# A change to a kernel

A Trainium2 kernel in Tile for eight cores. Each change is traced through the code before it is run; then its result is given, and at the end why.

## The inputs

From the reference program:

~~~python
kernel_name = 'mk_seq_preln_d1_jaxref_r4_cc7249'
~~~

The reference program's inputs, by name, type and shape, before any split over the cores:

~~~text
L0_attn_x: bfloat16 [16, 512, 256]
L0_attn_Wq: bfloat16 [256, 256]
L0_attn_bq: bfloat16 [256]
L0_attn_Wk: bfloat16 [256, 256]
L0_attn_bk: bfloat16 [256]
L0_attn_Wv: bfloat16 [256, 256]
L0_attn_bv: bfloat16 [256]
L0_attn_Wo: bfloat16 [256, 256]
L0_ffn_router_w: bfloat16 [8, 256]
L0_ffn_router_b: bfloat16 [8]
L0_ffn_temperature: bfloat16 [1]
L0_ffn_wg: bfloat16 [8, 256, 512]
L0_ffn_wp: bfloat16 [8, 256, 512]
L0_ffn_wo: bfloat16 [8, 512, 256]
~~~

## The kernel

This version passes the check below.

~~~python
from concourse import mybir
from concourse.masks import make_identity
FP = mybir.dt.float32
BF = mybir.dt.bfloat16
U32 = mybir.dt.uint32
A = mybir.ActivationFunctionType
O = mybir.AluOpType
X = mybir.AxisListType.X
CAP = 192
def input_shard_spec():
    return {"L0_attn_x": (("core_a", "core_b", "hbm"), None, None)}
def kernel(tc, ins, outs):
    nc = tc.nc
    v, s, g_, pe = nc.vector, nc.scalar, nc.gpsimd, nc.tensor
    x = ins["L0_attn_x"]
    out = outs[0]
    ALL = [list(range(8))]
    with tc.sbuf_pool(name="const", bufs=1) as cp, tc.sbuf_pool(name="work", bufs=2) as wp_, \
            tc.psum_pool(name="pm", bufs=2) as pm:
        xs = cp.tile([128, 8, 256], BF, name="xs")
        wn = {}
        for nm in ("k", "q"):
            wn[nm] = cp.tile([128, 2, 256], BF, name="wn" + nm)
        def ldx(b):
            nc.sync.dma_start(out=xs[:, 4 * b:4 * b + 4, :], in_=x[b].rearrange("(c p) e -> p c e", p=128))
        ldx(0)
        for nm in ("k", "q"):
            s.dma_start(out=wn[nm][:], in_=ins["L0_attn_W" + nm][:, :].rearrange("(c p) e -> p c e", p=128))
        wv_n = cp.tile([128, 2, 256], BF, name="wvn")
        s.dma_start(out=wv_n[:], in_=ins["L0_attn_Wv"][:, :].rearrange("(c p) e -> p c e", p=128))
        bqk = {}
        for nm in ("q", "k"):
            t = cp.tile([128, 4], BF, name=f"b{nm}")
            g_.memset(t[:], 0.0)
            src = ins["L0_attn_b" + nm][:].rearrange("(g i d) -> i d g", g=4, i=4)
            for i in range(4):
                nc.sync.dma_start(out=t[32 * i:32 * i + 16, :], in_=src[i])
            bqk[nm] = t
        bv = cp.tile([128, 256], BF, name="bv")
        s.dma_start(out=bv[:], in_=ins["L0_attn_bv"][:].partition_broadcast(128))
        ldx(1)
        wo_n = cp.tile([128, 2, 256], BF, name="won")
        nc.sync.dma_start(out=wo_n[:], in_=ins["L0_attn_Wo"][:, :].rearrange("(c p) e -> p c e", p=128))
        rb = cp.tile([128, 8], BF, name="rb")
        nc.sync.dma_start(out=rb[:], in_=ins["L0_ffn_router_b"][:].partition_broadcast(128))
        tmp = cp.tile([128, 1], BF, name="tmp")
        nc.sync.dma_start(out=tmp[:], in_=ins["L0_ffn_temperature"][:].partition_broadcast(128))
        rw_n = cp.tile([8, 256], BF, name="rwn")
        nc.sync.dma_start(out=rw_n[:], in_=ins["L0_ffn_router_w"][:, :])
        xrT = []
        for b in range(2):
            t = cp.tile([128, 2, 512], BF, name=f"xrT{b}")
            nc.sync.dma_start_transpose(out=t[:], in_=x[b])
            xrT.append(t)
        wg = cp.tile([128, 8, 2, 512], BF, name="wg")
        wpp = cp.tile([128, 8, 2, 512], BF, name="wpp")
        wo = cp.tile([128, 8, 4, 256], BF, name="wo")
        for e in range(8):
            nc.sync.dma_start(out=wg[:, e], in_=ins["L0_ffn_wg"][e].rearrange("(c p) f -> p c f", p=128))
            nc.sync.dma_start(out=wpp[:, e], in_=ins["L0_ffn_wp"][e].rearrange("(c p) f -> p c f", p=128))
            nc.sync.dma_start(out=wo[:, e], in_=ins["L0_ffn_wo"][e].rearrange("(c p) f -> p c f", p=128))
        ident = cp.tile([128, 128], BF, name="ident")
        make_identity(nc, ident[:])
        halfc = cp.tile([128, 4], FP, name="halfc")
        g_.memset(halfc[:], -0.5)
        ind = cp.tile([128, 4], FP, name="ind")
        sel4 = ident[:].rearrange("p (a b) -> p a b", a=4)
        for r in (16, 17, 18):
            v.tensor_reduce(ind[:, r - 16:r - 15], sel4[:, :, r], X, O.add)
        augq = cp.tile([128, 512], BF, name="augq")
        augk = cp.tile([128, 512], BF, name="augk")
        g_.memset(augq[:], 0.0)
        g_.memset(augk[:], 0.0)
        v.tensor_copy(augq[:, 0:1], ind[:, 0:1])
        v.tensor_copy(augq[:, 511:512], ind[:, 1:2])
        v.tensor_scalar(augk[:], augk[:], ind[:, 2:3], None, O.add)
        v.tensor_scalar(augk[:, 511:512], ind[:, 0:1], -4.0e9, ind[:, 2:3], O.mult, O.add)
        v.tensor_scalar(augk[:, 0:1], ind[:, 1:2], -4.0e9, ind[:, 2:3], O.mult, O.add)
        aug = {"q": augq, "k": augk}
        bqkf = {}
        for nm in ("q", "k"):
            t = cp.tile([128, 4], FP, name=f"bf{nm}")
            g_.tensor_copy(t[:], bqk[nm][:])
            bqkf[nm] = t
        identf = cp.tile([128, 128], FP, name="identf")
        g_.tensor_copy(identf[:], ident[:])
        ones = cp.tile([128, 128], FP, name="ones")
        g_.memset(ones[:], 1.0)
        onesb = cp.tile([128, 128], BF, name="onesb")
        g_.memset(onesb[:], 1.0)
        io8i = cp.tile([128, 8], mybir.dt.int32, name="io8i")
        g_.iota(io8i[:], pattern=[[1, 8]], base=0, channel_multiplier=0)
        io8 = cp.tile([128, 8], FP, name="io8")
        g_.tensor_copy(io8[:], io8i[:])
        triu = cp.tile([128, 128], BF, name="triu")
        g_.memset(triu[:], 1.0)
        g_.affine_select(out=triu[:], in_=triu[:], pattern=[[1, 128]], base=0, channel_multiplier=-1, compare_op=O.is_gt, fill=0.0)
        ioci = cp.tile([128, CAP], mybir.dt.int32, name="ioci")
        g_.iota(ioci[:], pattern=[[1, CAP]], base=0, channel_multiplier=0)
        ioc = cp.tile([128, CAP], BF, name="ioc")
        g_.tensor_copy(ioc[:], ioci[:])
        invT = cp.tile([128, 1], FP, name="invT")
        sumrw = cp.tile([128, 8], FP, name="sumrw")
        rwT = cp.tile([128, 2, 8], BF, name="rwT")
        woT = cp.tile([128, 2, 272], BF, name="woT")
        wvT = cp.tile([128, 2, 256], BF, name="wvT")
        wT = {}
        for nm in ("k", "q"):
            wT[nm] = cp.tile([128, 2, 16, 32], BF, name="wT" + nm)
            g_.memset(wT[nm][:], 0.0)
        def mm(shape, dt=FP, nm="mm"):
            return pm.tile(list(shape), dt, name=nm, tag="mm")
        def prep_qk(nm, eng):
            pt = mm([128, 2, 256], BF)
            for c in range(2):
                for f in range(2):
                    pe.transpose(pt[:, c, 128 * f:128 * f + 128], wn[nm][:, f, 128 * c:128 * c + 128], ident[:])
            src = pt[:].rearrange("p c (h d) -> p c h d", h=16)
            (s.copy if eng is s else v.tensor_copy)(wT[nm][:, :, :, 0:16], src)
        def prep_v():
            pt = mm([128, 2, 256], BF)
            for c in range(2):
                for f in range(2):
                    pe.transpose(pt[:, c, 128 * f:128 * f + 128], wv_n[:, f, 128 * c:128 * c + 128], ident[:])
            s.copy(wvT[:], pt[:])
        def prep_o():
            pt = mm([128, 2, 256], BF)
            for c in range(2):
                for f in range(2):
                    pe.transpose(pt[:, c, 128 * f:128 * f + 128], wo_n[:, f, 128 * c:128 * c + 128], ident[:])
            v.tensor_copy(woT[:, :, 0:256], pt[:])
            ptr = mm([128, 2, 8], BF)
            for c in range(2):
                pe.transpose(ptr[:, c, :], rw_n[:, 128 * c:128 * c + 128], ident[0:8, 0:8])
            v.tensor_copy(rwT[:], ptr[:])
        def prep_r():
            pM = mm([128, 3, 8])
            for c in range(2):
                for f in range(2):
                    pe.matmul(pM[:, c, :], wo_n[:, f, 128 * c:128 * c + 128], rwT[:, f, :], start=f == 0, stop=f == 1)
            for f in range(2):
                pe.matmul(pM[:, 2, :], onesb[:], rwT[:, f, :], start=f == 0, stop=f == 1)
            mh = wp_.tile([128, 2, 8], FP, name="mh")
            v.tensor_copy(woT[:, :, 256:264], pM[:, 0:2, :])
            v.tensor_copy(mh[:], woT[:, :, 256:264])
            v.tensor_tensor(woT[:, :, 264:272], pM[:, 0:2, :], mh[:], O.subtract)
            v.tensor_copy(sumrw[:], pM[:, 2, :])
            v.tensor_scalar(invT[:], tmp[:], 0.1, None, O.max)
            v.reciprocal(invT[:], invT[:])
        def lnstats(src):
            st = wp_.tile([128, 4, 6], FP, name="st")
            mv = wp_.tile([128, 4, 2], FP, name="mv")
            rs = wp_.tile([128, 4], FP, name="rs")
            for c in range(4):
                v.bn_stats(st[:, c, :], src[:, c, :])
                v.bn_aggr(mv[:, c, :], st[:, c, :])
            g_.tensor_scalar(rs[:], mv[:, :, 1], 1e-5, None, O.add)
            g_.tensor_tensor(rs[:], rs[:], halfc[:], O.pow)
            return mv, rs
        def lnapply(src, dst, mv, rs, eng):
            for c in range(4):
                eng.tensor_scalar(dst[:, c, :], src[:, c, :], mv[:, c, 0:1], rs[:, c:c + 1], O.subtract, O.mult)
        def tr_tok(src, dst, copy):
            pt = mm([128, 2, 512], BF)
            for e in range(2):
                for c in range(4):
                    pe.transpose(pt[:, e, 128 * c:128 * c + 128], src[:, c, 128 * e:128 * e + 128], ident[:])
            copy(dst[:], pt[:])
        ap_cm = tc.sbuf_pool(name="att", bufs=1)
        ap_ = ap_cm.__enter__()
        qT, kT, vA, xT1 = [], [], [], []
        for b in range(2):
            qT.append(ap_.tile([128, 4, 512], BF, name=f"qt{b}"))
            kT.append(ap_.tile([128, 4, 512], BF, name=f"kt{b}"))
            va = ap_.tile([128, 4, 16, 17], BF, name=f"va{b}")
            g_.memset(va[:, :, :, 16:17], 1.0)
            vA.append(va)
            xT1.append(ap_.tile([128, 2, 512], BF, name=f"xT{b}"))
        def ln1(b, eng):
            xn = ap_.tile([128, 4, 256], BF, name="xn", bufs=1)
            src = xs[:, 4 * b:4 * b + 4]
            lnapply(src, xn, *lnstats(src), eng)
            return xn
        def qk(b, gi, nm):
            dst = qT[b] if nm == "q" else kT[b]
            ps = mm([128, 512])
            for c in range(2):
                pe.matmul(ps[:], wT[nm][:, c, 4 * gi:4 * gi + 4, :].rearrange("p a b -> p (a b)"), xT1[b][:, c, :], start=c == 0, stop=c == 1)
            v.scalar_tensor_tensor(dst[:, gi, :], ps[:], bqkf[nm][:, gi:gi + 1], aug[nm][:], O.add, O.add)
        def vproj(b, t2):
            ps = mm([128, 2, 256])
            for t in range(2):
                for c in range(2):
                    pe.matmul(ps[:, t, :], xT1[b][:, c, 128 * (2 * t2 + t):128 * (2 * t2 + t) + 128], wvT[:, c, :], start=c == 0, stop=c == 1)
            v.tensor_tensor(vA[b][:, 2 * t2:2 * t2 + 2, :, 0:16], ps[:].rearrange("p t (h d) -> p t h d", h=16),
                            bv[:].rearrange("p (h d) -> p h d", h=16).unsqueeze(1).to_broadcast([128, 2, 16, 16]), O.add)
        mine = [cp.tile([128, 1024], BF, name=f"mine{b}") for b in range(2)]
        rcp = cp.tile([128, 2, 4, 2, 8], FP, name="rcp")
        attk = [cp.tile([128, 4, 256], BF, name=f"attk{b}") for b in range(2)]
        def scores(u):
            b, gi, kc = u
            tiles = []
            for pr in range(2):
                ps = psc.tile([128, 2, 512], FP, name="ps", tag="ps")
                tiles.append(ps)
                for j in range(2):
                    r = 32 * (2 * pr + j)
                    pe.matmul(ps[:, j, :], kT[b][r:r + 32, gi, 128 * kc:128 * kc + 128], qT[b][r:r + 32, gi, :],
                              start=True, stop=True, tile_position=(r, 0))
            return tiles
        def exps(tiles):
            out_ = []
            for ps in tiles:
                p = ap_.tile([128, 2, 512], BF, name="p", bufs=15)
                s.activation(p[:], ps[:], A.Exp, scale=0.25)
                out_.append(p)
            return out_
        def pv(b, gi, pr, pts):
            po = mm([128, 4, 2, 17])
            for j in range(2):
                for t in range(4):
                    for k in range(4):
                        pe.matmul(po[:, t, j, :], pts[k][pr][:, j, 128 * t:128 * t + 128], vA[b][:, k, 4 * gi + 2 * pr + j, :],
                                  start=k == 0, stop=k == 3)
            rc = rcp[:, b, gi, pr, :].rearrange("p (t i) -> p t i", t=4)
            v.reciprocal(rc, po[:, :, :, 16])
            h = 4 * gi + 2 * pr
            v.tensor_tensor(attk[b][:, :, 16 * h:16 * h + 32].rearrange("p t (i d) -> p t i d", i=2), po[:, :, :, 0:16],
                            rc.unsqueeze(3).to_broadcast([128, 4, 2, 16]), O.mult)
        def wt(nm, shape=(128, 4, 8), dt=FP):
            return wp_.tile(list(shape), dt, name=nm)
        def b4(a):
            return a.unsqueeze(2).to_broadcast([128, 4, 8])
        def b8(a):
            return a.unsqueeze(1).to_broadcast([128, 4, 8])
        res = [None, None]
        def after(b, tail):
            ev = s.copy if tail else v.tensor_copy
            st = {}
            def s_att():
                st["aT"] = wp_.tile([128, 2, 512], BF, name="aT", bufs=1)
                tr_tok(attk[b], st["aT"], ev)
                st["x1"] = wp_.tile([128, 4, 256], FP, name="x1")
                st["L"] = wt("L")
            def s_wo(t):
                def go():
                    ps = mm([128, 272])
                    for c in range(2):
                        pe.matmul(ps[:], st["aT"][:, c, 128 * t:128 * t + 128], woT[:, c, :], start=c == 0, stop=False)
                    for c in range(2):
                        pe.matmul(ps[:, 256:264], xrT[b][:, c, 128 * t:128 * t + 128], rwT[:, c, :], start=False, stop=c == 1)
                    v.tensor_tensor(st["x1"][:, t, :], ps[:, 0:256], xs[:, 4 * b + t, :], O.add)
                    v.tensor_reduce(st["L"][:, t, :], ps[:, 256:272].rearrange("p (a e) -> p e a", a=2), X, O.add)
                return go
            def s_ln():
                mv, rs = lnstats(st["x1"])
                st["xn"] = wp_.tile([128, 4, 256], BF, name="xn2")
                L = st["L"]
                t1 = wt("t1")
                v.tensor_tensor(t1[:], b4(mv[:, :, 0]), b8(sumrw[:]), O.mult)
                v.tensor_tensor(L[:], L[:], t1[:], O.subtract)
                v.tensor_tensor(L[:], L[:], b4(rs[:]), O.mult)
                v.tensor_tensor(L[:], L[:], b8(rb[:]), O.add)
                rm = wt("rm", (128, 4))
                v.tensor_reduce(rm[:], L[:], X, O.max)
                v.tensor_tensor(L[:], L[:], b4(rm[:]), O.subtract)
                lnapply(st["x1"], st["xn"], mv, rs, v if tail else g_)
            def s_c1():
                pt = mm([32, 128])
                pe.transpose(pt[:], st["L"][:].rearrange("p a b -> p (a b)"), identf[:])
                st["cm"] = wt("cm", (32, 1))
                v.tensor_reduce(st["cm"][:], pt[:], X, O.max)
            def s_c2():
                pt1 = mm([1, 32])
                pe.transpose(pt1[:], st["cm"][:], identf[0:32, 0:32])
                st["cm1"] = wt("cm1", (1, 8))
                v.tensor_reduce(st["cm1"][:], pt1[:].rearrange("p (a b) -> p b a", a=4), X, O.max)
            def s_c3():
                pcm = mm([128, 8])
                pe.matmul(pcm[:], ones[0:1, :], st["cm1"][:], start=True, stop=True)
                L = st["L"]
                v.tensor_tensor(L[:], L[:], b8(pcm[:]), O.subtract)
                st["K"] = wt("K")
                s.activation(st["K"][:], L[:], A.Exp, scale=invT[:])
                st["r"] = wt("rsk", (128, 4))
                st["c"] = wt("csk", (128, 8))
                st["G"] = wt("G")
            def s_acc():
                st["acc"] = wp_.tile([128, 4, 256], FP, name="acc")
                g_.tensor_tensor(st["acc"][:], st["x1"][:], st["xn"][:], O.add)
            def s_it(it):
                def go():
                    K, r, c, G = st["K"], st["r"], st["c"], st["G"]
                    if it:
                        v.tensor_tensor(G[:], K[:], b8(c[:]), O.mult)
                    v.tensor_reduce(r[:], (G if it else K)[:], X, O.add)
                    v.reciprocal(r[:], r[:])
                    pc = mm([128, 8])
                    for t in range(4):
                        pe.matmul(pc[:], r[:, t:t + 1].to_broadcast([128, 128]), K[:, t, :], start=t == 0, stop=t == 3)
                    v.reciprocal(c[:], pc[:])
                return go
            def s_top():
                K, r, c, G = st["K"], st["r"], st["c"], st["G"]
                v.tensor_tensor(G[:], K[:], b8(c[:]), O.mult)
                v.tensor_tensor(G[:], G[:], b4(r[:]), O.mult)
                m8 = wt("m8")
                ix = wt("ix", dt=U32)
                for t in range(4):
                    v.max(m8[:, t, :], G[:, t, :])
                    v.max_index(ix[:, t, :], m8[:, t, :], G[:, t, :])
                ixf = wt("ixf", (128, 4, 2))
                v.tensor_copy(ixf[:], ix[:, :, 0:2])
                o1 = wt("o1")
                m = wt("m", dt=BF)
                v.tensor_tensor(o1[:], b8(io8[:]), b4(ixf[:, :, 0]), O.is_equal)
                v.tensor_tensor(m[:], b8(io8[:]), b4(ixf[:, :, 1]), O.is_equal)
                v.tensor_tensor(m[:], o1[:], m[:], O.add)
                st["m"] = m
                pr = mm([128, 4, 8])
                pe.matmul(pr[:], triu[:], m[:], start=True, stop=False)
                for d in range(1, 4):
                    pe.matmul(pr[:, d:4, :], onesb[:], m[:, 0:4 - d, :], start=False, stop=d == 3)
                rk = wt("rk")
                v.scalar_tensor_tensor(rk[:], pr[:], 1.0, m[:], O.add, O.mult)
                v.tensor_scalar(rk[:], rk[:], -1.0, None, O.add)
                oh = wp_.tile([128, 4, 8, CAP], BF, name="oh")
                for e in range(8):
                    for t in range(4):
                        v.tensor_scalar(oh[:, t, e, :], ioc[:], rk[:, t, e:e + 1], None, O.is_equal)
                q = wt("q", (128, 4))
                v.tensor_reduce(q[:], G[:], X, O.add)
                v.tensor_scalar(q[:], q[:], 1e-8, 1e-8, O.add, O.mult)
                v.tensor_tensor(q[:], q[:], m8[:, :, 0], O.add)
                v.tensor_tensor(q[:], q[:], m8[:, :, 1], O.add)
                v.reciprocal(q[:], q[:])
                v.tensor_tensor(G[:], G[:], m[:], O.mult)
                gw = wt("gw", dt=BF)
                v.tensor_tensor(gw[:], G[:], b4(q[:]), O.mult)
                res[b] = (st["xn"], st["acc"], gw, oh)
            return [s_att] + [s_wo(t) for t in range(4)] + [s_ln, s_c1, s_c2, s_c3, s_acc] + [s_it(i) for i in range(3)] + [s_top]
        xn = ln1(0, v)
        prep_qk("k", s)
        prep_qk("q", s)
        tr_tok(xn, xT1[0], v.tensor_copy)
        qk(0, 0, "k")
        qk(0, 0, "q")
        units = [(b, gi, kc) for b in range(2) for gi in range(4) for kc in range(4)]
        bg = {}
        def at(n, f):
            bg.setdefault(n, []).append(f)
        at(0, prep_v)
        at(0, lambda: vproj(0, 0))
        at(1, lambda: vproj(0, 1))
        for gi in (1, 2, 3):
            at(4 * gi - 3, lambda gi=gi: qk(0, gi, "k"))
            at(4 * gi - 2, lambda gi=gi: qk(0, gi, "q"))
        xnb = []
        at(0, lambda: xnb.append(ln1(1, g_)))
        at(6, lambda: tr_tok(xnb[0], xT1[1], v.tensor_copy))
        at(7, prep_o)
        at(8, prep_r)
        at(10, lambda: vproj(1, 0))
        at(11, lambda: vproj(1, 1))
        at(11, lambda: qk(1, 0, "k"))
        at(12, lambda: qk(1, 0, "q"))
        for gi in (1, 2, 3):
            at(4 * gi + 9, lambda gi=gi: qk(1, gi, "k"))
            at(4 * gi + 10, lambda gi=gi: qk(1, gi, "q"))
        for n, f in enumerate(after(0, False)):
            at(18 + n, f)
        EN = {mybir.EngineType.PE, mybir.EngineType.Activation}
        psc_cm = tc.psum_pool(name="psc", bufs=3)
        psc = psc_cm.__enter__()
        with tc.manual_schedule(engines=EN):
            pend = scores(units[0])
            pts = {}
            for n, u in enumerate(units):
                nxt = scores(units[n + 1]) if n + 1 < len(units) else None
                pts.setdefault(n // 4, []).append(exps(pend))
                if n >= 4 and n % 4 < 2:
                    m = n // 4 - 1
                    pv(m // 4, m % 4, n % 4, pts[m])
                for f in bg.get(n, []):
                    f()
                pend = nxt
            for pr in range(2):
                pv(1, 3, pr, pts[7])
        psc_cm.__exit__(None, None, None)
        ap_cm.__exit__(None, None, None)
        tp_cm = tc.sbuf_pool(name="tail", bufs=1, reuse_waits="tile")
        tp_ = tp_cm.__enter__()
        every = [tp_.tile([128, 8, 1024], BF, name=f"every{b}") for b in range(2)]
        pt_cm = tc.psum_pool(name="ptl", bufs=6, reuse_waits="tile")
        ptl = pt_cm.__enter__()
        def tm(shape, dt=FP):
            return ptl.tile(list(shape), dt, name="tm", tag="tm")
        def sparse(b, xn, acc, gw, oh):
            ohf = oh[:].rearrange("p t e s -> p t (e s)")
            gsp = mm([128, 12, 2])
            for T in range(12):
                for t in range(4):
                    e0 = 2 * (T // 3)
                    pe.matmul(gsp[:, T, :], ohf[:, t, 128 * T:128 * T + 128], gw[:, t, e0:e0 + 2], start=t == 0, stop=t == 3)
            gs = tp_.tile([128, 12, 2], FP, name="gs")
            v.tensor_copy(gs[:], gsp[:])
            ohT = tp_.tile([128, 12, 512], BF, name="ohT", bufs=1)
            Y = tp_.tile([128, 12, 256], BF, name="Y", bufs=1)
            for ep in range(4):
                H = []
                for e in (2 * ep, 2 * ep + 1):
                    pgt = mm([128, 2, CAP])
                    for d in range(2):
                        for t in range(4):
                            pe.matmul(pgt[:, d, :], xn[:, t, 128 * d:128 * d + 128], oh[:, t, e, :], start=t == 0, stop=t == 3)
                    xg = tp_.tile([128, 2, CAP], BF, name="xg", bufs=3)
                    s.copy(xg[:], pgt[:])
                    h = tp_.tile([128, 4, CAP], BF, name="h", bufs=3)
                    H.append(h)
                    for f2 in range(2):
                        pg = tm([128, 2, CAP])
                        pp = tm([128, 2, CAP])
                        for f in range(2):
                            for w, dst in ((wg, pg), (wpp, pp)):
                                for c in range(2):
                                    pe.matmul(dst[:, f, :], w[:, e, c, 128 * (2 * f2 + f):128 * (2 * f2 + f) + 128], xg[:, c, :], start=c == 0, stop=c == 1)
                        rg = tp_.tile([128, 2, CAP], BF, name="rg", bufs=3)
                        s.activation(rg[:], pg[:], A.Relu)
                        v.tensor_tensor(h[:, 2 * f2:2 * f2 + 2, :], pp[:], rg[:], O.mult)
                for half in range(2):
                    pT = mm([128, 2, 512], BF) if half else mm([128, 512], BF)
                    tiles = (3 * ep + 1, 3 * ep + 2) if half else (3 * ep,)
                    for k, T in enumerate(tiles):
                        for t in range(4):
                            o = pT[:, k, 128 * t:128 * t + 128] if half else pT[:, 128 * t:128 * t + 128]
                            pe.transpose(o, ohf[:, t, 128 * T:128 * T + 128], ident[:])
                    (v.tensor_copy)(ohT[:, tiles[0]:tiles[-1] + 1, :], pT[:] if half else pT[:].unsqueeze(1))
                y0 = tm([128, 256])
                y1 = tm([128, 256])
                y2 = tm([128, 256])
                for f in range(4):
                    pe.matmul(y0[:], H[0][:, f, 0:128], wo[:, 2 * ep, f, :], start=f == 0, stop=f == 3)
                for f in range(4):
                    pe.matmul(y1[0:64, :], H[0][:, f, 128:192], wo[:, 2 * ep, f, :], start=f == 0, stop=f == 3, tile_position=(0, 0))
                    pe.matmul(y1[64:128, :], H[1][:, f, 0:64], wo[:, 2 * ep + 1, f, :], start=f == 0, stop=f == 3, tile_position=(0, 64))
                for f in range(4):
                    pe.matmul(y2[:], H[1][:, f, 64:192], wo[:, 2 * ep + 1, f, :], start=f == 0, stop=f == 3)
                T = 3 * ep
                s.mul(Y[:, T, :], y0[:], gs[:, T, 0:1])
                s.mul(Y[0:64, T + 1, :], y1[0:64, :], gs[0:64, T + 1, 0:1])
                s.mul(Y[64:128, T + 1, :], y1[64:128, :], gs[64:128, T + 1, 1:2])
                s.mul(Y[:, T + 2, :], y2[:], gs[:, T + 2, 1:2])
            for t in range(4):
                po = tm([128, 256])
                for T in range(12):
                    pe.matmul(po[:], ohT[:, T, 128 * t:128 * t + 128], Y[:, T, :], start=T == 0, stop=T == 11)
                v.tensor_tensor(mine[b][:].rearrange("p (t d) -> p t d", t=4)[:, t, :], po[:], acc[:, t, :], O.add)
        def send(b):
            with tc.collective(replica_groups=ALL, shared_outs=[every[b][:]], sems=1) as cc:
                (recv,) = cc.sems
                cc.remote_dma_broadcast_einops(every[b][:], mine[b][:], remote_sem=recv, repeat="R p f -> S p R f")
                cc.wait_inc(recv, 16, acquire=[every[b][:]])
            for r in range(8):
                nc.sync.dma_start(out=out[2 * r + b].rearrange("(t p) d -> p t d", p=128),
                                  in_=every[b][:, r, :].rearrange("p (t d) -> p t d", t=4))
        for f in after(1, True):
            f()
        for b in range(2):
            sparse(b, *res[b])
        send(0)
        send(1)
        pt_cm.__exit__(None, None, None)
        tp_cm.__exit__(None, None, None)
~~~

## The check

Each version is built for the chip and then run in the instruction-level simulator with its race detector on. The run must end, and the outputs must be finite and agree with the reference within bounds. A version can fail by a data race, a semaphore race, a deadlock, NaN or inf, wrong values, a read of memory that it has not written, or a refusal by the build. The simulator fills memory that was never written with NaN and refuses most reads of bytes that still belong to an earlier tile. Tile gives a tile its slot at its first write; tiles of one tag take their slots in the order in which the code first writes them, while other ready work may be reordered; a deadlock over slots is found when the kernel is built.

## Change 1, to the kernel above

~~~diff
--- before.py
+++ after.py
@@ -242,20 +242,27 @@
                 tr_tok(attk[b], st["aT"], ev)
                 st["x1"] = wp_.tile([128, 4, 256], FP, name="x1")
                 st["L"] = wt("L")
-            def s_wo(t):
+                st["st"] = wt("st", (128, 4, 6))
+                st["mv"] = wt("mv", (128, 4, 2))
+                st["rs"] = wt("rs", (128, 4))
+                st["xn"] = wp_.tile([128, 4, 256], BF, name="xn2")
+            def s_wo(ts):
                 def go():
-                    ps = mm([128, 272])
-                    for c in range(2):
-                        pe.matmul(ps[:], st["aT"][:, c, 128 * t:128 * t + 128], woT[:, c, :], start=c == 0, stop=False)
-                    for c in range(2):
-                        pe.matmul(ps[:, 256:264], xrT[b][:, c, 128 * t:128 * t + 128], rwT[:, c, :], start=False, stop=c == 1)
-                    v.tensor_tensor(st["x1"][:, t, :], ps[:, 0:256], xs[:, 4 * b + t, :], O.add)
-                    v.tensor_reduce(st["L"][:, t, :], ps[:, 256:272].rearrange("p (a e) -> p e a", a=2), X, O.add)
+                    for t in ts:
+                        ps = mm([128, 272])
+                        for c in range(2):
+                            pe.matmul(ps[:], st["aT"][:, c, 128 * t:128 * t + 128], woT[:, c, :], start=c == 0, stop=False)
+                        for c in range(2):
+                            pe.matmul(ps[:, 256:264], xrT[b][:, c, 128 * t:128 * t + 128], rwT[:, c, :], start=False, stop=c == 1)
+                        v.tensor_tensor(st["x1"][:, t, :], ps[:, 0:256], xs[:, 4 * b + t, :], O.add)
+                        v.tensor_reduce(st["L"][:, t, :], ps[:, 256:272].rearrange("p (a e) -> p e a", a=2), X, O.add)
+                        v.bn_stats(st["st"][:, t, :], st["x1"][:, t, :])
+                        v.bn_aggr(st["mv"][:, t, :], st["st"][:, t, :])
                 return go
             def s_ln():
-                mv, rs = lnstats(st["x1"])
-                st["xn"] = wp_.tile([128, 4, 256], BF, name="xn2")
-                L = st["L"]
+                mv, rs, L = st["mv"], st["rs"], st["L"]
+                g_.tensor_scalar(rs[:], mv[:, :, 1], 1e-5, None, O.add)
+                g_.tensor_tensor(rs[:], rs[:], halfc[:], O.pow)
                 t1 = wt("t1")
                 v.tensor_tensor(t1[:], b4(mv[:, :, 0]), b8(sumrw[:]), O.mult)
                 v.tensor_tensor(L[:], L[:], t1[:], O.subtract)
@@ -264,20 +271,17 @@
                 rm = wt("rm", (128, 4))
                 v.tensor_reduce(rm[:], L[:], X, O.max)
                 v.tensor_tensor(L[:], L[:], b4(rm[:]), O.subtract)
-                lnapply(st["x1"], st["xn"], mv, rs, v if tail else g_)
+                lnapply(st["x1"], st["xn"], mv, rs, g_)
+                g_.tensor_tensor(st["x1"][:], st["x1"][:], st["xn"][:], O.add)
             def s_c1():
-                pt = mm([32, 128])
-                pe.transpose(pt[:], st["L"][:].rearrange("p a b -> p (a b)"), identf[:])
-                st["cm"] = wt("cm", (32, 1))
-                v.tensor_reduce(st["cm"][:], pt[:], X, O.max)
+                pt = mm([8, 4, 128])
+                for t in range(4):
+                    pe.transpose(pt[:, t, :], st["L"][:, t, :], identf[:])
+                st["cm"] = wt("cm", (8, 1))
+                v.tensor_reduce(st["cm"][:], pt[:].rearrange("p a b -> p (a b)"), X, O.max)
             def s_c2():
-                pt1 = mm([1, 32])
-                pe.transpose(pt1[:], st["cm"][:], identf[0:32, 0:32])
-                st["cm1"] = wt("cm1", (1, 8))
-                v.tensor_reduce(st["cm1"][:], pt1[:].rearrange("p (a b) -> p b a", a=4), X, O.max)
-            def s_c3():
                 pcm = mm([128, 8])
-                pe.matmul(pcm[:], ones[0:1, :], st["cm1"][:], start=True, stop=True)
+                pe.matmul(pcm[:], st["cm"][:].to_broadcast([8, 128]), identf[0:8, 0:8], start=True, stop=True)
                 L = st["L"]
                 v.tensor_tensor(L[:], L[:], b8(pcm[:]), O.subtract)
                 st["K"] = wt("K")
@@ -285,29 +289,33 @@
                 st["r"] = wt("rsk", (128, 4))
                 st["c"] = wt("csk", (128, 8))
                 st["G"] = wt("G")
-            def s_acc():
-                st["acc"] = wp_.tile([128, 4, 256], FP, name="acc")
-                g_.tensor_tensor(st["acc"][:], st["x1"][:], st["xn"][:], O.add)
+                st["R"] = wt("R", dt=BF)
+                v.tensor_reduce(st["r"][:], st["K"][:], X, O.add)
+                v.reciprocal(st["r"][:], st["r"][:])
+                v.tensor_tensor(st["R"][:], st["K"][:], b4(st["r"][:]), O.mult)
             def s_it(it):
                 def go():
                     K, r, c, G = st["K"], st["r"], st["c"], st["G"]
-                    if it:
-                        v.tensor_tensor(G[:], K[:], b8(c[:]), O.mult)
-                    v.tensor_reduce(r[:], (G if it else K)[:], X, O.add)
-                    v.reciprocal(r[:], r[:])
                     pc = mm([128, 8])
                     for t in range(4):
-                        pe.matmul(pc[:], r[:, t:t + 1].to_broadcast([128, 128]), K[:, t, :], start=t == 0, stop=t == 3)
+                        pe.matmul(pc[:], onesb[:], st["R"][:, t, :], start=t == 0, stop=t == 3)
                     v.reciprocal(c[:], pc[:])
+                    v.tensor_tensor(G[:], K[:], b8(c[:]), O.mult)
+                    if it < 2:
+                        v.tensor_reduce(r[:], G[:], X, O.add)
+                        v.reciprocal(r[:], r[:])
+                        v.tensor_tensor(st["R"][:], K[:], b4(r[:]), O.mult)
+                    else:
+                        s_m()
                 return go
-            def s_top():
-                K, r, c, G = st["K"], st["r"], st["c"], st["G"]
-                v.tensor_tensor(G[:], K[:], b8(c[:]), O.mult)
+            def s_m():
+                r, G = st["r"], st["G"]
                 v.tensor_tensor(G[:], G[:], b4(r[:]), O.mult)
                 m8 = wt("m8")
                 ix = wt("ix", dt=U32)
                 for t in range(4):
                     v.max(m8[:, t, :], G[:, t, :])
+                for t in range(4):
                     v.max_index(ix[:, t, :], m8[:, t, :], G[:, t, :])
                 ixf = wt("ixf", (128, 4, 2))
                 v.tensor_copy(ixf[:], ix[:, :, 0:2])
@@ -316,7 +324,10 @@
                 v.tensor_tensor(o1[:], b8(io8[:]), b4(ixf[:, :, 0]), O.is_equal)
                 v.tensor_tensor(m[:], b8(io8[:]), b4(ixf[:, :, 1]), O.is_equal)
                 v.tensor_tensor(m[:], o1[:], m[:], O.add)
-                st["m"] = m
+                st["m"], st["m8"] = m, m8
+                st["oh"] = [wp_.tile([128, 4, 2, CAP], BF, name=f"oh{k}") for k in range(4)]
+            def s_top():
+                G, m, m8 = st["G"], st["m"], st["m8"]
                 pr = mm([128, 4, 8])
                 pe.matmul(pr[:], triu[:], m[:], start=True, stop=False)
                 for d in range(1, 4):
@@ -324,10 +335,8 @@
                 rk = wt("rk")
                 v.scalar_tensor_tensor(rk[:], pr[:], 1.0, m[:], O.add, O.mult)
                 v.tensor_scalar(rk[:], rk[:], -1.0, None, O.add)
-                oh = wp_.tile([128, 4, 8, CAP], BF, name="oh")
-                for e in range(8):
-                    for t in range(4):
-                        v.tensor_scalar(oh[:, t, e, :], ioc[:], rk[:, t, e:e + 1], None, O.is_equal)
+                st["rk"] = rk
+                s_oh(0)()
                 q = wt("q", (128, 4))
                 v.tensor_reduce(q[:], G[:], X, O.add)
                 v.tensor_scalar(q[:], q[:], 1e-8, 1e-8, O.add, O.mult)
@@ -337,8 +346,14 @@
                 v.tensor_tensor(G[:], G[:], m[:], O.mult)
                 gw = wt("gw", dt=BF)
                 v.tensor_tensor(gw[:], G[:], b4(q[:]), O.mult)
-                res[b] = (st["xn"], st["acc"], gw, oh)
-            return [s_att] + [s_wo(t) for t in range(4)] + [s_ln, s_c1, s_c2, s_c3, s_acc] + [s_it(i) for i in range(3)] + [s_top]
+                res[b] = (st["xn"], st["x1"], gw, st["oh"])
+            def s_oh(k):
+                def go():
+                    for e in range(2):
+                        for t in range(4):
+                            v.tensor_scalar(st["oh"][k][:, t, e, :], ioc[:], st["rk"][:, t, 2 * k + e:2 * k + e + 1], None, O.is_equal)
+                return go
+            return [s_att, s_wo((0, 1)), s_wo((2, 3)), s_ln, s_c1, s_c2] + [s_it(i) for i in range(3)] + [s_top] + [s_oh(k) for k in (1, 2, 3)]
         xn = ln1(0, v)
         prep_qk("k", s)
         prep_qk("q", s)
@@ -369,7 +384,7 @@
             at(4 * gi + 10, lambda gi=gi: qk(1, gi, "q"))
         for n, f in enumerate(after(0, False)):
             at(18 + n, f)
-        EN = {mybir.EngineType.PE, mybir.EngineType.Activation}
+        EN = {mybir.EngineType.PE, mybir.EngineType.Activation, mybir.EngineType.DVE}
         psc_cm = tc.psum_pool(name="psc", bufs=3)
         psc = psc_cm.__enter__()
         with tc.manual_schedule(engines=EN):
@@ -395,66 +410,93 @@
         ptl = pt_cm.__enter__()
         def tm(shape, dt=FP):
             return ptl.tile(list(shape), dt, name="tm", tag="tm")
-        def sparse(b, xn, acc, gw, oh):
-            ohf = oh[:].rearrange("p t e s -> p t (e s)")
-            gsp = mm([128, 12, 2])
-            for T in range(12):
-                for t in range(4):
-                    e0 = 2 * (T // 3)
-                    pe.matmul(gsp[:, T, :], ohf[:, t, 128 * T:128 * T + 128], gw[:, t, e0:e0 + 2], start=t == 0, stop=t == 3)
-            gs = tp_.tile([128, 12, 2], FP, name="gs")
-            v.tensor_copy(gs[:], gsp[:])
-            ohT = tp_.tile([128, 12, 512], BF, name="ohT", bufs=1)
+        def sparse(b):
+            xn, acc, gw, oh = res[b]
+            gs = tp_.tile([128, 12, 2], FP, name="gs", bufs=2)
+            ohT = tp_.tile([128, 12, 512], BF, name="ohT", bufs=2)
             Y = tp_.tile([128, 12, 256], BF, name="Y", bufs=1)
+            xg, H = {}, {}
+            ohf = [o[:].rearrange("p t e s -> p t (e s)") for o in oh]
+            def gates():
+                gsp = mm([128, 12, 2])
+                for T in range(12):
+                    k = T // 3
+                    for t in range(4):
+                        pe.matmul(gsp[:, T, :], ohf[k][:, t, 128 * (T % 3):128 * (T % 3) + 128], gw[:, t, 2 * k:2 * k + 2], start=t == 0, stop=t == 3)
+                return lambda: v.tensor_copy(gs[:], gsp[:])
+            def gather(e):
+                pgt = tm([128, 2, CAP])
+                for d in range(2):
+                    for t in range(4):
+                        pe.matmul(pgt[:, d, :], xn[:, t, 128 * d:128 * d + 128], oh[e // 2][:, t, e % 2, :], start=t == 0, stop=t == 3)
+                xg[e] = tp_.tile([128, 2, CAP], BF, name="xg", bufs=3)
+                H[e] = tp_.tile([128, 4, CAP], BF, name="h", bufs=4)
+                return lambda: s.copy(xg[e][:], pgt[:])
+            def gp(e, f2):
+                pg = tm([128, 2, CAP])
+                pp = tm([128, 2, CAP])
+                for w, dst in ((wg, pg), (wpp, pp)):
+                    for f in range(2):
+                        for c in range(2):
+                            pe.matmul(dst[:, f, :], w[:, e, c, 128 * (2 * f2 + f):128 * (2 * f2 + f) + 128], xg[e][:, c, :], start=c == 0, stop=c == 1)
+                def ev():
+                    rg = tp_.tile([128, 2, CAP], BF, name="rg", bufs=3)
+                    s.activation(rg[:], pg[:], A.Relu)
+                    v.tensor_tensor(H[e][:, 2 * f2:2 * f2 + 2, :], pp[:], rg[:], O.mult)
+                return ev
+            def trans(ep, half):
+                tiles = (3 * ep + 1, 3 * ep + 2) if half else (3 * ep,)
+                pT = mm([128, len(tiles), 512], BF)
+                for k, T in enumerate(tiles):
+                    for t in range(4):
+                        pe.transpose(pT[:, k, 128 * t:128 * t + 128], ohf[ep][:, t, 128 * (T % 3):128 * (T % 3) + 128], ident[:])
+                return lambda: v.tensor_copy(ohT[:, tiles[0]:tiles[-1] + 1, :], pT[:])
+            def yy(ep):
+                y0, y1, y2 = tm([128, 256]), tm([128, 256]), tm([128, 256])
+                H0, H1 = H[2 * ep], H[2 * ep + 1]
+                for f in range(4):
+                    pe.matmul(y0[:], H0[:, f, 0:128], wo[:, 2 * ep, f, :], start=f == 0, stop=f == 3)
+                for f in range(4):
+                    pe.matmul(y1[0:64, :], H0[:, f, 128:192], wo[:, 2 * ep, f, :], start=f == 0, stop=f == 3, tile_position=(0, 0))
+                    pe.matmul(y1[64:128, :], H1[:, f, 0:64], wo[:, 2 * ep + 1, f, :], start=f == 0, stop=f == 3, tile_position=(0, 64))
+                for f in range(4):
+                    pe.matmul(y2[:], H1[:, f, 64:192], wo[:, 2 * ep + 1, f, :], start=f == 0, stop=f == 3)
+                def ev():
+                    T = 3 * ep
+                    s.mul(Y[:, T, :], y0[:], gs[:, T, 0:1])
+                    s.mul(Y[0:64, T + 1, :], y1[0:64, :], gs[0:64, T + 1, 0:1])
+                    s.mul(Y[64:128, T + 1, :], y1[64:128, :], gs[64:128, T + 1, 1:2])
+                    s.mul(Y[:, T + 2, :], y2[:], gs[:, T + 2, 1:2])
+                return ev
+            PO = {}
+            def comb(t, last):
+                if not last:
+                    PO[t] = tm([128, 256])
+                po = PO[t]
+                for T in range(9, 12) if last else range(9):
+                    pe.matmul(po[:], ohT[:, T, 128 * t:128 * t + 128], Y[:, T, :], start=T == 0, stop=T == 11)
+                if not last:
+                    return None
+                return lambda: v.tensor_tensor(mine[b][:].rearrange("p (t d) -> p t d", t=4)[:, t, :], po[:], acc[:, t, :], O.add)
+            seq = [lambda: gather(0), lambda: gather(1), gates]
             for ep in range(4):
-                H = []
                 for e in (2 * ep, 2 * ep + 1):
-                    pgt = mm([128, 2, CAP])
-                    for d in range(2):
-                        for t in range(4):
-                            pe.matmul(pgt[:, d, :], xn[:, t, 128 * d:128 * d + 128], oh[:, t, e, :], start=t == 0, stop=t == 3)
-                    xg = tp_.tile([128, 2, CAP], BF, name="xg", bufs=3)
-                    s.copy(xg[:], pgt[:])
-                    h = tp_.tile([128, 4, CAP], BF, name="h", bufs=3)
-                    H.append(h)
-                    for f2 in range(2):
-                        pg = tm([128, 2, CAP])
-                        pp = tm([128, 2, CAP])
-                        for f in range(2):
-                            for w, dst in ((wg, pg), (wpp, pp)):
-                                for c in range(2):
-                                    pe.matmul(dst[:, f, :], w[:, e, c, 128 * (2 * f2 + f):128 * (2 * f2 + f) + 128], xg[:, c, :], start=c == 0, stop=c == 1)
-                        rg = tp_.tile([128, 2, CAP], BF, name="rg", bufs=3)
-                        s.activation(rg[:], pg[:], A.Relu)
-                        v.tensor_tensor(h[:, 2 * f2:2 * f2 + 2, :], pp[:], rg[:], O.mult)
-                for half in range(2):
-                    pT = mm([128, 2, 512], BF) if half else mm([128, 512], BF)
-                    tiles = (3 * ep + 1, 3 * ep + 2) if half else (3 * ep,)
-                    for k, T in enumerate(tiles):
-                        for t in range(4):
-                            o = pT[:, k, 128 * t:128 * t + 128] if half else pT[:, 128 * t:128 * t + 128]
-                            pe.transpose(o, ohf[:, t, 128 * T:128 * T + 128], ident[:])
-                    (v.tensor_copy)(ohT[:, tiles[0]:tiles[-1] + 1, :], pT[:] if half else pT[:].unsqueeze(1))
-                y0 = tm([128, 256])
-                y1 = tm([128, 256])
-                y2 = tm([128, 256])
-                for f in range(4):
-                    pe.matmul(y0[:], H[0][:, f, 0:128], wo[:, 2 * ep, f, :], start=f == 0, stop=f == 3)
-                for f in range(4):
-                    pe.matmul(y1[0:64, :], H[0][:, f, 128:192], wo[:, 2 * ep, f, :], start=f == 0, stop=f == 3, tile_position=(0, 0))
-                    pe.matmul(y1[64:128, :], H[1][:, f, 0:64], wo[:, 2 * ep + 1, f, :], start=f == 0, stop=f == 3, tile_position=(0, 64))
-                for f in range(4):
-                    pe.matmul(y2[:], H[1][:, f, 64:192], wo[:, 2 * ep + 1, f, :], start=f == 0, stop=f == 3)
-                T = 3 * ep
-                s.mul(Y[:, T, :], y0[:], gs[:, T, 0:1])
-                s.mul(Y[0:64, T + 1, :], y1[0:64, :], gs[0:64, T + 1, 0:1])
-                s.mul(Y[64:128, T + 1, :], y1[64:128, :], gs[64:128, T + 1, 1:2])
-                s.mul(Y[:, T + 2, :], y2[:], gs[:, T + 2, 1:2])
-            for t in range(4):
-                po = tm([128, 256])
-                for T in range(12):
-                    pe.matmul(po[:], ohT[:, T, 128 * t:128 * t + 128], Y[:, T, :], start=T == 0, stop=T == 11)
-                v.tensor_tensor(mine[b][:].rearrange("p (t d) -> p t d", t=4)[:, t, :], po[:], acc[:, t, :], O.add)
+                    seq += [lambda e=e: gp(e, 0), lambda e=e: gp(e, 1)]
+                    if e == 2 * ep and ep:
+                        seq.append(lambda ep=ep: yy(ep - 1))
+                    if e + 2 < 8:
+                        seq.append(lambda e=e: gather(e + 2))
+                    seq.append(lambda ep=ep, e=e: trans(ep, e % 2))
+            seq.append(lambda: yy(3))
+            seq += [lambda t=t, l=l: comb(t, l) for t, l in ((0, 0), (1, 0), (0, 1), (2, 0), (1, 1), (3, 0), (2, 1), (3, 1))]
+            ev = None
+            for f in seq:
+                nev = f()
+                if ev:
+                    ev()
+                ev = nev
+                yield
+            ev()
         def send(b):
             with tc.collective(replica_groups=ALL, shared_outs=[every[b][:]], sems=1) as cc:
                 (recv,) = cc.sems
@@ -463,10 +505,16 @@
             for r in range(8):
                 nc.sync.dma_start(out=out[2 * r + b].rearrange("(t p) d -> p t d", p=128),
                                   in_=every[b][:, r, :].rearrange("p (t d) -> p t d", t=4))
-        for f in after(1, True):
-            f()
-        for b in range(2):
-            sparse(b, *res[b])
+        with tc.manual_schedule(engines=EN):
+            gen = sparse(0)
+            for f in after(1, True):
+                f()
+                for _ in range(2):
+                    next(gen, None)
+            for _ in gen:
+                pass
+            for _ in sparse(1):
+                pass
         send(0)
         send(1)
         pt_cm.__exit__(None, None, None)
~~~

### Trace

1. The hunks, in order.
- `s_att` now also creates `st`, `mv`, `rs` and `xn2`. `s_wo(ts)` handles two token tiles and adds `bn_stats`/`bn_aggr`.
- `s_ln` does its own pow on GpSimd, always uses `lnapply(..., g_)`, and adds `xn` into `x1` in place. Tag `acc` goes.
- `s_c1` makes four transposes into `[8, 4, 128]`. `s_c2` makes one matmul and absorbs `s_c3`.
- A bf16 `R` replaces the fp32 stationary `r` broadcast. `s_it` is rotated and ends in `s_m`.
- `oh` becomes `oh0..oh3`, filled by `s_oh(k)`.
- `EN` gains DVE.
- `sparse` becomes a generator with delayed evacuation. `pgt` moves from `mm` to `tm`; `ohT` and `gs` get 2 buffers, `h` gets 4.
- The tail interleaves `after(1, True)` with `sparse(0)` inside a second manual schedule.

2. Step count of `after(0, False)`: 1 + 2 + 1 + 1 + 1 + 3 + 1 + 3 = 13, placed at units 18 to 30 of 0..31. All run, so `res[0]` and all four `oh` tiles of b=0 are traced before `gen = sparse(0)`. `res[b]` is read in the generator body, at the first `next`. `res[1]` is set in `s_top`, before `sparse(1)` starts.

3. Statistics. `lnstats` also uses tags `st`, `mv`, `rs`, with the same shapes `[128,4,6]`, `[128,4,2]`, `[128,4]` and two slots. The users are ln1(0), ln1(1), after(0) and after(1), in that order, and each has readers traced before the next but one. `bn_stats` on `x1[:, t, :]` follows the `tensor_tensor` that writes that slice. All t from 0 to 3 are covered by (0,1) and (2,3), so `mv[:, :, 1]` is fully written before `s_ln`.

4. In-place `x1`: does anything still need the old value? `lnapply` reads `x1` four times before the GpSimd add is traced; `bn_stats` is earlier. The only later reader is `acc[:, t, :]` in `comb`, which wants x1+xn. The Trainium skill's GPSIMD page warns that successive Pool instructions do not order the cores, but each operand here keeps its partitions, and Tile tracks the dependency. Closed.

5. Column maximum. `st["L"][:, t, :]` is [128, 8]; its transpose is [8, 128], so four fill `pt` with 2048 bytes, exactly one bank. The max over 512 columns gives `cm` [8,1]. The matmul has stationary `cm` broadcast to [8,128] and moving `identf[0:8,0:8]`: out[m,n] = sum over k of cm[k]·I[k,n] = cm[n], fp32 on both sides. This equals the old result. `L - pcm` has one PSUM input.

6. Sinkhorn order. Old: r = 1/sum(K·c), c = 1/sum(rK), three times, then G = K·c·r. New: `s_c2` forms r from K; it 0 makes c and G=K·c, then a new r and R; it 1 likewise; it 2 makes c and G, and `s_m` multiplies by the r from it 1's end. That is three r and three c updates, the same pairing. `onesb` transposed times `R` sums K·r over tokens and broadcasts to 128 rows.

7. Does bf16 `R` break values? Each element errs by at most about 2^-9 relative; averaged over 512 tokens c moves about 1e-4. K and G stay fp32. The router logits already pass through bf16 `aT`, a larger perturbation. A top-2 flip needs a near tie, so a small residual risk remains. `R` is a `tensor_tensor` output, not a bf16 reduction; reductions still go to fp32 `r`.

8. `oh` indices. `oh{k}` is [128,4,2,192], flattened to 384 = 3·128, so `128 * (T % 3)` ends at 384 at most. T=4 maps to k=1, columns 128:256: slots 128..191 of e=2 and 0..63 of e=3, as `yy` assumes with `gs` columns 0 and 1. `s_oh(k)` reads `rk` column 2k+e. All eight experts are covered.

9. Generator order: is any tile read before its delayed evacuation is traced? The sequence begins gather0, gather1, gates, gp(0,0), gp(0,1), gather2, trans(0,0), gp(1,0), gp(1,1), gather3, trans(0,1), gp(2,0), gp(2,1), yy(0), gather4, trans(1,0). Each `ev()` follows the next `f()`. `xg[0]` is copied during gather1 and `xg[2]` during trans(0,0), both before their `gp`. `H[1]`'s second half is written after gather3, before yy(0). `gs` is copied after gp(0,0), before yy(0)'s `s.mul`. At the end: trans(3,1), yy(3) with that copy after it, comb(0,0) with yy(3)'s evacuation, comb(1,0), comb(0,1). First combs read T 0..8 only, whose `Y` came from yy(0) to yy(2); T 9..11 is read after yy(3)'s `ev`. Closed.

10. Slots of `tm` (6). The worst adjacent demand is gp (2) then yy (3) = 5, or yy (3) plus a single. For the combs: y0,y1,y2,p0,p1,p2, then p3 takes a slot freed by y0. sparse(1)'s gathers take those of y1 and y2. `xg`: the fourth tile's write comes after gp(0,*) is done. `h`: `H[4]` is first written after yy(0) has read `H[0]`. No cycle.

11. Slots of `mm` (2) with DVE in fixed order: can `after(1)` need a slot whose release lies later on DVE? Step i is followed by items 2i and 2i+1, so only odd items are pending. Gates is item 2, trans are 6, 10, 15, 19, 24. Item 15 is pending at step 8, `s_it(2)`, which takes one `mm` tile; the other slot held it(1)'s `pc`, already evacuated. Item 19 is pending at step 10, `s_oh(1)`, which takes none. `s_wo`, taking two tiles, runs with gather1 or gp(0,0) pending, both `tm`. In the attention loop each `mm` tile is evacuated right after its write in code order, and DVE's waits on GpSimd results point backward. Closed.

12. PSUM groups. `PO[t]` stays open while others run, but each tile has its own bank (2+6=8), so no foreign `start` clears its bits. Within `pgt` and `pg`, groups run one after the other. `y1` halves sit in different quadrants, as the zero region requires.

13. SBUF at the tail: const about 82.9 KB, work about 42 KB without `acc`, tail 32768+192+24576+6144+2304+6144+2304 = 74432 bytes. The sum is near 200000 against about 212992 usable. It fits. `Y` with one buffer: sparse(1) overwrites it only after sparse(0)'s combs, earlier on PE.

14. Weighing. No fault was found. The riskiest new access is a pending `mm` tile held across `after(1)` under fixed DVE order, closed by the odd/even count of step 11. What remains is bf16 `R` near a routing tie and manual-schedule behaviour not printed. The forecast is that it passes.

Verdict before the run: it passes the check (chance of passing: 85 in 100).

### Result

The version passed the check.

## Why change 1 passed

A near version read memory that it had not written, or went out of bounds:

~~~text
concourse.bass_interp.WorkerFailure: Worker process crashed during simulation: 1 (exit code 1), 2 (exit code 1), 3 (exit code 1), 4 (exit code 1), 5 (exit code 1), 6 (exit code 1), 7 (exit code 1), 8 (exit code 1)
Worker 1 raised RuntimeError: Attempt to read data for sbuf tensor Y_1521 (id: 168) accessed memory that's uninitialized
(The other workers' errors are in this exception's `raised`, and on stderr.)
~~~

From that version to this one:

~~~diff
--- before.py
+++ after.py
@@ -469,8 +469,13 @@
                     s.mul(Y[:, T + 2, :], y2[:], gs[:, T + 2, 1:2])
                 return ev
-            def comb(t):
-                po = tm([128, 256])
-                for T in range(12):
+            PO = {}
+            def comb(t, last):
+                if not last:
+                    PO[t] = tm([128, 256])
+                po = PO[t]
+                for T in range(9, 12) if last else range(9):
                     pe.matmul(po[:], ohT[:, T, 128 * t:128 * t + 128], Y[:, T, :], start=T == 0, stop=T == 11)
+                if not last:
+                    return None
                 return lambda: v.tensor_tensor(mine[b][:].rearrange("p (t d) -> p t d", t=4)[:, t, :], po[:], acc[:, t, :], O.add)
             seq = [lambda: gather(0), lambda: gather(1), gates]
@@ -484,5 +489,5 @@
                     seq.append(lambda ep=ep, e=e: trans(ep, e % 2))
             seq.append(lambda: yy(3))
-            seq += [lambda t=t: comb(t) for t in range(4)]
+            seq += [lambda t=t, l=l: comb(t, l) for t, l in ((0, 0), (1, 0), (0, 1), (2, 0), (1, 1), (3, 0), (2, 1), (3, 1))]
             ev = None
             for f in seq:
~~~

The easiest place to break was the end of `sparse`. The driver runs `nev = f()` before the previous item's `ev()`, so an item's matmuls are traced ahead of the evacuation returned by the item before it. `seq.append(lambda: yy(3))` returns the `s.mul` lines that write `Y` tiles 9, 10 and 11, and the first comb is the next item.

In the near version that item was `comb(0)` with `for T in range(12)`. It read `Y[:, 9, :]` to `Y[:, 11, :]` before those writes had been traced. The message fits: an uninitialized read of sbuf tensor `Y_1521`. It names no instruction, but only `comb` reads `Y`, and only the first comb is traced before yy(3)'s evacuation, so the reader is among its last three matmuls.

Here `for T in range(9, 12) if last else range(9)` limits (0, 0) to T 0..8, written by yy(0) to yy(2). The order (0, 0), (1, 0), (0, 1) traces yy(3)'s evacuation straight after (0, 0), so (0, 1) reads written bytes. `PO[t]` keeps the sum in one PSUM tile, with start at T 0 and stop at T 11.

The rule comes from the code and the message: Tile tracks a read only against writes already traced, so a producer in a delayed closure must be traced before its reader.

On a chip. No chip run of this version is shown, and a pass in the simulator leaves that open.

The trace in hindsight. One figure is false: step 7 bounds the rounding of `R` at about 2^-9, but bf16 keeps eight significant bits, so an element can err by up to 2^-8 relative; its estimate of about 1e-4 for c still holds. Step 9 decided it: it placed yy(3)'s copy after comb(0,0) and before comb(0,1), and noted that the first combs read T 0..8 only. That is what the near version's run bears out. Step 14 instead named the pending `mm` tile as the riskiest access; the count behind that holds, with item 15 pending at `s_it(2)`. The result settles, in the simulator, step 7's doubt about bf16 `R` for these inputs and step 14's doubt about building the manual schedule with DVE in it.

To carry over. When a change delays each stage's evacuation until after the next stage is issued, check at every stage boundary, the last included, that the next stage reads nothing the pending closure has yet to write.
